# A change to a kernel

A Trainium2 kernel in raw Bass. Each change is traced through the code before it is run; then its result is given, and at the end why.

## The inputs

From the reference program:

~~~python
kernel_name = 'mk_sandwich_d1_jaxref_r4_64e541'
~~~

The reference program's inputs, by name, type and shape:

~~~text
L0_attn_x: float32 [2, 2048, 256]
L0_attn_Wq: float32 [256, 256]
L0_attn_Wk: float32 [256, 256]
L0_attn_Wv: float32 [256, 256]
L0_attn_Wo: float32 [256, 256]
L0_attn_q_norm_w: float32 [16]
L0_attn_k_norm_w: float32 [16]
L0_ffn_w1_w: float32 [1024, 256]
L0_ffn_w1_s: float32 [1024]
L0_ffn_w2_w: float32 [1024, 256]
L0_ffn_w2_s: float32 [1024]
L0_ffn_h1_w: float32 [1024, 1024]
L0_ffn_h1_s: float32 [1024]
L0_ffn_h2_w: float32 [1024, 1024]
L0_ffn_h2_s: float32 [1024]
L0_ffn_w3_w: float32 [256, 1024]
L0_ffn_w3_s: float32 [256]
~~~

## The kernel

This version passes the check below. Parts that the changes do not touch are left out, as marked.

~~~python
from contextlib import ExitStack
import numpy as np
import concourse.bass as bass
from concourse import mybir
F32 = mybir.dt.float32
F32R = mybir.dt.float32r
I32 = mybir.dt.int32
ALU = mybir.AluOpType
ACT = mybir.ActivationFunctionType
AX = mybir.AxisListType
P = 128
B, T, D = 2, 2048, 256
H, HD = 16, 16
HID = 1024
NT = B * T // P
TPB = T // P
DC = D // P
HC = HID // P
QH = 4
NU = B * H // QH
QW = 512
NQT = T // QW
KPQ = QW // P
ROWS = 4 * HD + 1
# ... lines 25 to 29 left out
NG = NT // TG
# ... lines 31 to 36 left out
class Arena:
    def __init__(self, nc, start):
        self.nc, self.at = nc, start
    def __call__(self, name, shape, dt=F32):
        t = self.nc.alloc_sbuf_tensor_at(name, shape, dt, offset=self.at)
        self.at += -(-4 * int(np.prod(shape[1:])) // 32) * 32
        return t
def at(it, per, n):
    return it * per + n
# ... lines 46 to 48 left out
def wait_apart(eng, passed, sem, value):
    eng.wait_ge(sem, value)
    eng.sem_inc(passed, 1)
class Chain:
    def __init__(self, eng, passed, sem, base=0):
        self.eng, self.passed, self.sem, self.base, self.n = eng, passed, sem, base, 0
    def __call__(self, ins):
        self.n += 1
        ins.then_inc(self.sem, 1)
        wait_apart(self.eng, self.passed, self.sem, self.base + self.n)
def ahead(it, j):
    return (it + j // TG, j % TG)
def peeled(eng, n, body):
    body(0, True, False)
    with eng.Fori(1, n - 1) as it:
        body(it, False, False)
    body(n - 1, False, True)
def score_banks():
    out = []
    for qt in reversed(range(NQT)):
        banks, k0 = [], KPQ * qt
        for h in range(QH):
            banks.append(([(k0, h, 0, 512, 0)], [0]))
        for h in range(QH):
            banks.append(([(k0 + 1, h, 128, 384, 0), (k0 + 3, h, 384, 128, 384)], [0, 384]))
        for h in range(0, QH, 2):
            banks.append(([(k0 + 2, h, 256, 256, 0), (k0 + 2, h + 1, 256, 256, 256)], [0, 256]))
        for kb in reversed(range(k0)):
            for h in range(QH):
                banks.append(([(kb, h, 0, 512, 0)], []))
        out.append((qt, banks))
    return out
def score_groups():
    pairs = {3: 2, 2: 3, 1: 1, 0: 2}
    groups = []
    for qt, banks in score_banks():
        n = pairs[qt]
# ... lines 86 to 88 left out
        for i, c in enumerate(cuts):
            groups.append((qt, banks[at_:at_ + c], i == len(cuts) - 1))
            at_ += c
# ... lines 92 to 98 stand in the diff
FIRST = {}
for _i, (_qt, _banks, _) in enumerate(GROUPS):
    for _items, _ in _banks:
        FIRST.setdefault(_items[0][0] // KPQ, _i)
LAST = {qt: i for i, (qt, _, ends) in enumerate(GROUPS) if ends}
def build(nc, x, wq, wk, wv, wo, qw, kw, cos, sin, wffn, w1s, w2s, h1s, h2s, w3s, out):
    def dram(name, shape):
# ... lines 106 to 111 stand in the diff
    with ExitStack() as top:
        g = Shared()
        g.passed = top.enter_context(nc.semaphore("passed"))
        g.kq_in = [top.enter_context(nc.semaphore(f"kq_in{i}")) for i in range(NQT)]
        arena = Arena(nc, -(-nc.sbuf_base // 32) * 32)
        g.ident = arena("ident", [P, P])
# ... lines 118 to 120 left out
        weights_at = arena.at
        work_at = weights_at + W_KEPT * W_CHUNK * 4
        g.Wr = Arena(nc, weights_at)("Wr", [P, W_CHUNKS, W_CHUNK], F32R)
        g.Wf = Arena(nc, weights_at)("Wf", [P, W_CHUNKS, W_CHUNK])
        work = Arena(nc, work_at)
# ... lines 126 to 140 stand in the diff
        def ps(name, shape):
            return ctx.enter_context(nc.psum_tensor(name, shape, F32))
        def sem(name):
            return ctx.enter_context(nc.semaphore(name))
        X = low("X", [P, NT, D])
        shift = low("shift", [B * H, T])
        W = s_("W", [P, DC, 3 * D])
        C = s_("C", [P, TPB, HD // 2])
        S = s_("S", [P, TPB, HD // 2])
        nw = s_("nw", [P, 2, HD])
        nw_raw = s_("nw_raw", [P, 2, HD])
        T1 = s_("T1", [P, TPB, 2, HD])
        T2 = s_("T2", [P, TPB, 2, HD])
        stats = s_("stats", [P, NT, 6])
        mv = s_("mv", [P, NT, 2])
        std = s_("std", [P, NT])
        rstd = s_("rstd", [P, NT])
# ... lines 158 to 160 left out
        ms = s_("ms", [P, 2, 2 * H])
        rms = s_("rms", [P, 2, 2 * H])
        ri = s_("ri", [P, 2, 2 * H])
# ... lines 164 to 167 left out
        nmr = s_("nmr", [P, NT])
        w_max = s_("w_max", [P, 2])
        w_prod = s_("w_prod", [P, 1])
        hi = low("hi", [P, 2, 4, 2 * P], F32R)
        lo = low("lo", [P, 2, 4, 2 * P], F32R)
# ... lines 173 to 176 left out
        x_in = [sem(f"x_in{i}") for i in range(4)]
        w_in = sem("w_in")
        tab_in = sem("tab_in")
# ... lines 180 to 186 stand in the diff
        norm_ready = sem("norm_ready")
        var_ready = sem("var_ready")
        std_ready = sem("std_ready")
        xn_ready = sem("xn_ready")
        xt_ready = sem("xt_ready")
        xnT_ready = sem("xnT_ready")
# ... lines 193 to 198 stand in the diff
        rb_ready = sem("rb_ready")
        ri_ready = sem("ri_ready")
        rc_ready = sem("rc_ready")
# ... lines 202 to 207 left out
        with nc.Block() as block:
            @block.sync
            def _(sp):
                for s in range(2):
                    sp.nop().then_inc(parts_out[s], 64)
                for i in range(4):
                    n = NT // 4
                    sp.dma_start(X[:, i * n:(i + 1) * n, :], xv[:, i * n:(i + 1) * n, :]).then_inc(x_in[i], 16)
                    if i == 0:
                        for j, w in enumerate((wq, wk, wv)):
                            sp.dma_start(W[:, :, j * D:(j + 1) * D],
                                         w.rearrange("(c p) n -> p c n", p=P)).then_inc(w_in, 16)
                        sp.dma_start(C[:], cos.rearrange("(t p) d -> p t d", p=P)).then_inc(tab_in, 16)
# ... lines 221 to 226 stand in the diff
                    for s in range(2):
                        for part, (buf, ready) in enumerate(((hi, hi_ready), (lo, lo_ready))):
                            sp.wait_ge(ready, at(it, TG, 2 * s + 2))
                            for qk in range(2):
                                dst = qk_parts[part, qk, it // (NG // B)].rearrange("(c p) t -> p c t", p=P)[
                                    :, :, bass.ds((it % (NG // B)) * TG * P + 2 * s * P, 2 * P)]
                                sp.dma_start(dst, buf[:, s, 2 * qk:2 * qk + 2, :].bitcast(F32)).then_inc(
                                    parts_out[s], 16)
                with sp.Fori(0, NG // B) as it:
# ... lines 236 to 247 stand in the diff
            @block.gpsimd
            def _(pool):
                pool.memset(ident[:], 0.0).then_inc(ident_ready, 1)
                pool.wait_ge(ident_ready, 1)
# ... lines 252 to 259 stand in the diff
                        pool.wait_ge(rb_ready, at(it, TG, j + 1))
                        pool.tensor_tensor(rc[:, s, :], ra[:, s, :], rb[:, s, :], ALU.add).then_inc(rc_ready, 1)
                        pool.wait_ge(rc_ready, at(it, TG, j + 1))
                        pool.wait_ge(ri_ready, at(it, TG, j + 1))
                        wait(pool, tq_ready, at(it, TG, j - 1))
                        pool.tensor_tensor(rd[:, s, :].rearrange("p (g d) -> p g d", d=HD),
                                           rc[:, s, :].rearrange("p (g d) -> p g d", d=HD),
                                           ri[:, s, :].unsqueeze(2).to_broadcast([P, 2 * H, HD]),
                                           ALU.mult).then_inc(rd_ready, 1)
                peeled(pool, NG, body)
            @block.scalar
            def _(act):
                act.wait_ge(var_ready, 1)
                nc.scalar.activation(std[:], mv[:, :, 1], ACT.Sqrt).then_inc(std_ready, 1)
                def put_xn(it, j):
                    s, t = j % 2, it * TG + j
                    wait(act, xt_ready, at(it, TG, j - 1))
                    nc.scalar.activation(xn[:, s, :], X[:, t, :], ACT.Identity, bias=nmr[:, bass.ds(t, 1)],
                                         scale=rstd[:, bass.ds(t, 1)]).then_inc(xn_ready, 1)
# ... lines 279 to 288 left out
                def body(it, first, last):
                    for j in range(TG):
                        s = j % 2
                        if not (last and j >= TG - 2):
                            put_xn(*ahead(it, j + 2))
                        if not (last and j == TG - 1):
                            put_xnT(*ahead(it, j + 1))
                        act.wait_ge(qkv_ready, at(it, TG, j + 1))
                        wait(act, ms_ready, at(it, TG, j - 1))
                        nc.scalar.activation(sq[:, s, :], p_qk[s][:], ACT.Square).then_inc(sq_ready, 1)
                        nc.scalar.copy(
                            vres[:, bass.ds((it // (NG // B)) * (H // QH), H // QH),
                                 (it % (NG // B)) * TG + j, :],
                            p_v[s][:].rearrange("p (u e) -> p u e", e=QH * HD)).then_inc(v_ready, 1)
                        act.wait_ge(ms_ready, at(it, TG, j + 1))
                        wait(act, ri_ready, at(it, TG, j - 1))
                        nc.scalar.activation(rms[:, s, :], ms[:, s, :], ACT.Sqrt).then_inc(rms_ready, 1)
                        if not (first and j < 2):
                            put_hi(*ahead(it, j - 2))
                act.wait_ge(norm_ready, 1)
# ... lines 309 to 311 left out
                peeled(act, NG, body)
                put_hi(NG - 1, TG - 2)
# ... lines 314 to 324 stand in the diff
                    for t in range(i * n, (i + 1) * n):
                        nc.vector.bn_stats(stats[:, t, :], X[:, t, :]).then_inc(dve_step, 1)
                for t in range(NT):
                    if t == 0:
                        dve.wait_ge(dve_step, NT)
                    nc.vector.bn_aggr(mv[:, t, :], stats[:, t, :]).then_inc(dve_step, 1)
# ... lines 331 to 336 stand in the diff
                half = HD // 2
                for qk in range(2):
                    for a in range(2):
                        own = nw[:, qk, a * half:(a + 1) * half].unsqueeze(1).to_broadcast([P, TPB, half])
                        other = nw[:, qk, (1 - a) * half:(2 - a) * half].unsqueeze(1).to_broadcast([P, TPB, half])
                        dst = slice(a * half, (a + 1) * half)
                        step(nc.vector.tensor_tensor(T1[:, :, qk, dst], C[:], own, ALU.mult))
# ... lines 344 to 353 stand in the diff
                step(nc.vector.tensor_scalar(w_prod[:], w_prod[:], float(HD), None, ALU.mult))
                dve.wait_ge(zeros_ready, 1)
                nc.vector.tensor_scalar(shift[:], shift[:], w_prod[0:B * H, 0:1], None,
# ... lines 357 to 364 left out
                def body(it, first, last):
                    for j in range(TG):
                        s = j % 2
                        pos = (it % (NG // B)) * TG + j
                        dve.wait_ge(sq_ready, at(it, TG, j + 1))
                        wait(dve, rms_ready, at(it, TG, j - 1))
                        nc.vector.tensor_reduce(ms[:, s, :], sq[:, s, :].rearrange("p (g d) -> p g d", d=HD),
                                                AX.X, ALU.add).then_inc(reduced, 1)
                        dve.wait_ge(reduced, at(it, TG, j + 1))
                        nc.vector.tensor_scalar(ms[:, s, :], ms[:, s, :], 1.0 / HD, RMS_EPS,
                                                ALU.mult, ALU.add).then_inc(ms_ready, 1)
                        wait(dve, rc_ready, at(it, TG, j - 1))
                        dve.wait_ge(sq_ready, at(it, TG, j + 1))
                        qk4 = p_qk[s][:].rearrange("p (k h d) -> p k h d", k=2, d=HD)
                        ra4 = ra[:, s, :].rearrange("p (k h d) -> p k h d", k=2, d=HD)
                        rb4 = rb[:, s, :].rearrange("p (k h d) -> p k h d", k=2, d=HD)
                        nc.vector.tensor_tensor(ra4, qk4, T1[:, pos].unsqueeze(2).to_broadcast([P, 2, H, HD]),
                                                ALU.mult)
                        for a in range(2):
                            ins = nc.vector.tensor_tensor(
                                rb4[:, :, :, a * half:(a + 1) * half], qk4[:, :, :, (1 - a) * half:(2 - a) * half],
                                T2[:, pos, :, a * half:(a + 1) * half].unsqueeze(2).to_broadcast([P, 2, H, half]),
                                ALU.mult)
                        ins.then_inc(rb_ready, 1)
                        dve.wait_ge(rms_ready, at(it, TG, j + 1))
                        wait(dve, rd_ready, at(it, TG, j - 1))
                        nc.vector.reciprocal(ri[:, s, :], rms[:, s, :]).then_inc(ri_ready, 1)
                        if not (first and j < 2):
                            put_lo(*ahead(it, j - 2))
                peeled(dve, NG, body)
# ... lines 395 to 397 left out
            def _(pe):
                pe.wait_ge(ident_ready, 2)
                def turn_x(it, j):
# ... lines 401 to 403 left out
                    for c in range(DC):
                        ins = pe.transpose(p_tp[s][:, c, :], xn[:, s, c * P:(c + 1) * P], ident[:])
                    ins.then_inc(xt_ready, 1)
                def turn_qk(it, j):
# ... lines 408 to 410 left out
                    for c in range(4):
                        ins = pe.transpose(p_tq[s][:, c, :], rd[:, s, c * P:(c + 1) * P], ident[:])
                    ins.then_inc(tq_ready, 1)
                def body(it, first, last):
                    for j in range(TG):
                        s = j % 2
                        if not (last and j == TG - 1):
                            turn_x(*ahead(it, j + 1))
                        pe.wait_ge(xnT_ready, at(it, TG, j + 1))
                        wait(pe, rb_ready, at(it, TG, j - 1))
                        for c in range(DC):
                            pe.matmul(p_qk[s][:], xnT[:, s, c, :], W[:, c, 0:2 * D], start=(c == 0),
                                      stop=(c == DC - 1))
                        wait(pe, v_ready, at(it, TG, j - 1))
                        for c in range(DC):
                            ins = pe.matmul(p_v[s][:], xnT[:, s, c, :], W[:, c, 2 * D:3 * D], start=(c == 0),
                                            stop=(c == DC - 1))
                        ins.then_inc(qkv_ready, 1)
                        if not (first and j < 2):
                            turn_qk(*ahead(it, j - 2))
# ... lines 431 to 443 left out
def load_shift(sp, neg_max, QT, u, piece, landed):
    src = neg_max.rearrange("(u o h) t -> u o h t", h=QH, o=1)[u, :, :, piece * QW:(piece + 1) * QW]
    sp.dma_start(QT[4 * HD:ROWS, :, piece * QW:(piece + 1) * QW].bitcast(F32), src).then_inc(landed, 16)
def rowmax(nc, g, s_, qk_parts, neg_max):
    QT, KT, ident, passed = g.QT, g.KT, g.ident, g.passed
    with ExitStack() as ctx:
        def sem(name):
            return ctx.enter_context(nc.semaphore(name))
# ... lines 452 to 454 left out
        mx = s_("mx", [P, QH * TPB])
        neg = s_("neg", [QH * TPB, P], F32R)
# ... lines 457 to 466 left out
        NR = QH * TPB
        NLOAD = 8 * NQT * 16
        def unbounded(eng):
            return eng.If(eng.value_load(g.qk_small[0:1, 0:1], min_val=0, max_val=1) == 0)
        with nc.Block() as block:
            @block.sync
            def _(sp):
                with unbounded(sp):
                    for piece in range(NQT):
                        load_quad_piece(sp, qk_parts, QT, KT, 0, piece, loaded)
                    with sp.Fori(0, NU) as u:
                        wait_apart(sp, passed, turned, u + 1)
                        for piece in range(NQT):
                            load_quad_piece(sp, qk_parts, QT, KT, (u + 1) % NU, piece, loaded)
                        wait_apart(sp, passed, neg_ready, u + 1)
                        sp.dma_start(neg_max.rearrange("(u h) (t p) -> u (h t) p", h=QH, p=P)[u],
                                     neg[:].bitcast(F32)).then_inc(neg_out, 16)
                    sp.wait_ge(neg_out, NU * 16)
                    sp.wait_ge(loaded, (NU + 1) * NLOAD)
# ... lines 486 to 493 left out
            def _(pe):
                with unbounded(pe):
                    pe.wait_ge(consts_r, 2)
                    with pe.Fori(0, NU) as u:
                        pe.wait_ge(loaded, at(u, NLOAD, NLOAD))
                        for n in range(NR):
                            h, qb = n // TPB, n % TPB
# ... lines 501 to 503 left out
                            q = QT[0:4 * HD, h, qb * P:(qb + 1) * P]
                            for k0 in range(0, keys - P, QW):
                                k1 = min(k0 + QW, keys - P)
                                pe.matmul(buf[:, k0:k1], q, KT[0:4 * HD, h, k0:k1], start=True, stop=True)
                            pe.matmul(buf[:, keys - P:keys], q, KT[0:4 * HD, h, keys - P:keys], start=True, stop=False)
                            pe.matmul(buf[:, keys - P:keys], ident_r[:], future[:], start=False,
                                      stop=True).then_inc(rows_ready, 1)
                        wait_apart(pe, passed, mx_ready, at(u, NR, NR + 2))
                        pe.transpose(p_s[0][0:NR, 0:P], mx[:], ident[:]).then_inc(turned, 1)
                        pe.wait_ge(neg_ready, u + 1)
            @block.vector
            def _(dve):
                with unbounded(dve):
                    dve.wait_ge(consts, 2)
                    nc.vector.tensor_copy(future[:], future_f[:]).then_inc(consts_r, 1)
                    nc.vector.tensor_copy(ident_r[:], ident[:]).then_inc(consts_r, 1)
                    dve.nop().then_inc(mx_ready, 2)
                    with dve.Fori(0, NU) as u:
                        for n in range(NR):
                            keys = (n % TPB + 1) * P
                            dve.wait_ge(rows_ready, at(u, NR, n + 1))
                            nc.vector.tensor_reduce(mx[:, n:n + 1], p_s[n % 2][:, 0:keys], AX.X,
                                                    ALU.max).then_inc(mx_ready, 1)
# ... lines 527 to 533 stand in the diff
            return ctx.enter_context(nc.semaphore(name))
# ... lines 535 to 546 stand in the diff
        probs_ready = sem("probs_ready")
        masked = sem("masked")
        probs_used = sem("probs_used")
        o_copied = sem("o_copied")
        den_ready = sem("den_ready")
        rden_ready = sem("rden_ready")
        o_ready = sem("o_ready")
        o_out = [sem(f"o_out{i}") for i in range(2)]
        NDMA = 9 * 16
        with nc.Block() as block:
            @block.sync
            def _(sp):
                for s in range(2):
                    sp.nop().then_inc(o_out[s], 64)
# ... lines 561 to 567 stand in the diff
                            wait_apart(sp, passed, scores_ready, at(u, NGR, LAST[piece] + 1))
                            load_quad_piece(sp, qk_parts, QT, KT, u + 1, piece, kq_in[piece])
                            load_shift(sp, neg_max, QT, u + 1, piece, kq_in[piece])
                        if i == 1 and not last:
                            wait_apart(sp, passed, w_step, at(u, 3, 3))
                            sp.dma_start(staged[:], wffn[u + 1]).then_inc(w_in, 16)
                        wait_apart(sp, passed, o_ready, at(u, NQT, i + 1))
                        for h in range(QH):
# ... lines 576 to 582 stand in the diff
                    sp.wait_ge(o_out[s], (NU * NQT // 2 + 1) * 64)
            @block.gpsimd
# ... lines 585 to 591 stand in the diff
                def mask(buf, kinds):
                    b0 = 0
                    while b0 < len(kinds):
# ... lines 595 to 602 left out
                        if tri:
                            ins = nc.gpsimd.affine_select(out=v, in_=v, compare_op=ALU.is_ge, fill=0.0, base=0,
                                                          pattern=[[0, v.shape[1]], [1, P]],
# ... lines 606 to 612 stand in the diff
                            n += 1
                            wait_apart(pool, passed, probs_ready, at(u, NGR, i + 1 + 2))
# ... lines 615 to 628 stand in the diff
                with act.Fori(0, NU) as u:
                    for i, (qt, banks, ends) in enumerate(GROUPS):
                        n = len(banks) * QW
                        act.wait_ge(scores_ready, at(u, NGR, i + 1))
                        act.wait_ge(probs_used, at(u, NGR, i + 1))
                        nc.scalar.activation(probs[i % NPB][:, 0:n], p_s[i % 2][:, 0:n],
                                             ACT.Exp).then_inc(probs_ready, 1)
            @block.tensor
            def _(pe):
                pe.nop().then_inc(probs_used, NPB)
                def scores(u, i):
                    qt, banks, _ = GROUPS[i]
                    for piece in range(NQT):
                        if i == FIRST[piece]:
                            pe.wait_ge(kq_in[piece], at(u, NDMA, NDMA))
                    pe.wait_ge(probs_ready, at(u, NGR, i + 1))
                    for n, (items, _) in enumerate(banks):
                        for kb, h, q0, w, c in items:
                            ins = pe.matmul(p_s[i % 2][:, n * QW + c:n * QW + c + w],
                                            KT[:, h, kb * P:(kb + 1) * P],
                                            QT[:, h, qt * QW + q0:qt * QW + q0 + w],
                                            start=True, stop=True)
                    ins.then_inc(scores_ready, 1)
                def values(u, i):
                    qt, banks, ends = GROUPS[i]
                    order = NQT - 1 - qt
                    if i == 0 or GROUPS[i - 1][0] != qt:
                        pe.wait_ge(o_copied, at(u, NQT, order + 1))
                    if qt == NQT - 1:
                        piece = min(kb for items, _ in banks for kb, *_ in items) // KPQ
                        pe.wait_ge(v_in, at(u, NQT, NQT - piece))
                    pe.wait_ge(probs_ready, at(u, NGR, i + 1 + 2))
                    if HAS_TRI[i]:
                        pe.wait_ge(masked, at(u, NMASK, sum(HAS_TRI[:i + 1])))
                    for n, (items, _) in enumerate(banks):
                        for kb, h, q0, w, c in items:
                            ins = pe.matmul(p_o[order % 2][h * STRIP:(h + 1) * STRIP, q0:q0 + w],
                                            V[:, kb, h, :], probs[i % NPB][:, n * QW + c:n * QW + c + w],
                                            start=(kb == KPQ * qt), stop=(kb == (0 if qt else 3)),
                                            skip_group_check=True)
                    ins.then_inc(probs_used, 1)
                def body(u, first, last):
                    for i in range(NGR):
                        if i + 2 < NGR:
# ... lines 673 to 686 stand in the diff
                def round_weights(u):
                    dve.wait_ge(w_in, at(u, 16, 16))
                    nc.vector.tensor_copy(g.Wr[:, u, :], staged[:]).then_inc(w_step, 1)
# ... lines 690 to 693 left out
                    nc.vector.tensor_reduce(g.w_diff[:, bass.ds(u, 1)], staged[:], AX.X, ALU.max,
                                            apply_absolute_value=True).then_inc(w_step, 1)
                with dve.Fori(0, NU) as u:
                    for i, qt in enumerate(reversed(range(NQT))):
                        dve.wait_ge(probs_used, at(u, NGR, LAST[qt] + 1 + NPB))
                        nc.vector.tensor_copy(o_sb[i % 2][:], p_o[i % 2][:]).then_inc(o_copied, 1)
# ... lines 700 to 709 stand in the diff
    ident, passed = g.ident, g.passed
    N_LATE = W_CHUNKS - W_KEPT
    with ExitStack() as ctx:
        def sem(name):
            return ctx.enter_context(nc.semaphore(name))
        Wo = s_("Wo", [P, DC, D])
        X = s_("X_again", [P, NT, D])
# ... lines 717 to 721 left out
        mv = s_("mv2", [P, 2, TG, 2])
# ... lines 723 to 743 left out
        std_ready = sem("std_m")
# ... lines 745 to 749 left out
        NCH = X2_STEP + TG + TG + 1
        with nc.Block() as block:
            @block.sync
            def _(sp):
                sp.nop().then_inc(stored, 32)
                sp.dma_start(Wo[:], wo.rearrange("(c p) n -> p c n", p=P)).then_inc(wo_in, 16)
                def load(turn):
                    sp.dma_start(at_in[:], attn_t[turn // (NG // B)].rearrange("(c p) t -> p c t", p=P)[
                        :, :, bass.ds((turn % (NG // B)) * QW, QW)]).then_inc(attn_in, 16)
                load(0)
                sp.dma_start(X[:], x.rearrange("(t p) d -> p t d", p=P)).then_inc(x_in, 16)
                for i in range(N_LATE):
                    sp.dma_start(staged[:, i, :], wffn[W_KEPT + i]).then_inc(w_in, 16)
                with sp.Fori(0, NG) as it:
                    wait_apart(sp, passed, y_ready, at(it, TG, TG))
                    load((it + 1) % NG)
                    wait_apart(sp, passed, step_m, at(it, NCH, X2_STEP))
                    sp.dma_start(x2_s.rearrange("(g t) p d -> g p t d", t=TG)[it], x2[:]).then_inc(stored, 16)
                    wait_apart(sp, passed, xfT_ready, at(it, TG, TG))
                    sp.dma_start(xf_t.rearrange("(c p) t -> p c t", p=P)[:, :, bass.ds(it * QW, QW)],
# ... lines 770 to 773 left out
            def _(pe):
                pe.wait_ge(wo_in, 16)
                with pe.Fori(0, NG) as it:
# ... lines 777 to 783 left out
                    for j in range(TG):
                        for c in range(DC):
                            ins = pe.transpose(p_x[j][:, c, :], xf[:, j, c * P:(c + 1) * P], ident[:])
# ... lines 787 to 798 left out
            def _(act):
# ... lines 800 to 802 left out
                with act.Fori(0, NG) as it:
                    for k in range(2):
                        act.wait_ge(var_ready, at(it, 2, k + 1))
                        nc.scalar.activation(sd[:, k], mv[:, k, :, 1], ACT.Sqrt).then_inc(std_ready, 1)
# ... lines 807 to 811 left out
            def _(dve):
                dve.wait_ge(x_in, 16)
                with dve.Fori(0, NG) as it:
                    step = Chain(dve, passed, step_m, at(it, NCH, 0))
# ... lines 816 to 822 left out
                    dve.wait_ge(std_ready, at(it, 2, 1))
# ... lines 824 to 837 left out
                    dve.wait_ge(std_ready, at(it, 2, 2))
# ... lines 839 to 852 left out
def ffn(nc, g, s_, wffn, w1s, w2s, h1s, h2s, w3s, x2_s, xf_t, out):
    passed = g.passed
    with ExitStack() as ctx:
        def sem(name):
            return ctx.enter_context(nc.semaphore(name))
# ... lines 858 to 864 left out
        mv = s_("mv3", [P, TG, 2])
# ... lines 866 to 896 left out
        std_ready = sem("std_f")
        ob_ready = sem("ob_ready")
        out_done = sem("out_done")
        NCH = TG + TG + 1 + TG
# ... lines 901 to 916 left out
        with nc.Block() as block:
            @block.sync
            def _(sp):
# ... lines 920 to 930 left out
                with sp.If(sp.value_load(g.w_exact[0:1, 0:1], min_val=0, max_val=1) == 0):
                    for i in range(W_CHUNKS):
                        sp.dma_start(g.Wf[:, i, :], wffn[i]).then_inc(w_in[max(0, (i + 1) // 4)], 16)
# ... lines 934 to 937 left out
                def body(it, first):
                    wait_apart(sp, passed, pe_ready, at(it, USES, 2 * HC))
                    load_xf((it + 1) % NG)
                    if not first:
                        wait_apart(sp, passed, ob_ready, it)
                        store(it - 1)
                        load_x2(it)
# ... lines 945 to 1016 left out
            def _(act):
                act.nop().then_inc(h23_ready, 2 * HC)
                act.wait_ge(s_in, 5 * 16)
                def tail(turn):
                    act.wait_ge(var_ready, turn + 1)
                    nc.scalar.activation(sd[:], mv[:, :, 1], ACT.Sqrt).then_inc(std_ready, 1)
                def program(exact):
                    def body(it, first):
                        for m in range(HC):
                            n = 2 * m
                            act.wait_ge(pe_ready, at(it, USES, n + 1))
                            act.wait_ge(h1_ready, at(it, HC, m + 1))
                            nc.scalar.activation(gate[m % 2][:], bank[n % NBK][:], ACT.Silu,
                                                 scale=S[:, 0, m:m + 1]).then_inc(gate_ready, 1)
                        if not first:
                            tail(it - 1)
                        for layer, whole_out in ((2, hb), (3, ha)):
                            for m in range(HC):
                                n = layer * HC + m
                                k = (layer - 1) * HC + m
                                act.wait_ge(pe_ready, at(it, USES, n + 1))
                                if exact:
                                    act.wait_ge(parts_ready, at(it, NPARTS, 2 * k + 2))
                                dst = temp[k % NT_][:] if exact else whole_out[:, m, :]
                                nc.scalar.activation(dst, bank[n % NBK][:], ACT.Gelu,
                                                     scale=S[:, layer, m:m + 1]).then_inc(h23_ready, 1)
# ... lines 1043 to 1048 left out
            def _(dve):
# ... lines 1050 to 1066 left out
                def tail(turn):
                    step = Chain(dve, passed, step_f, at(turn, NCH, 0))
# ... lines 1069 to 1073 left out
                    nc.vector.tensor_scalar(mv[:, :, 1], mv[:, :, 1], LN_EPS, None, ALU.add).then_inc(var_ready, 1)
                    dve.wait_ge(std_ready, turn + 1)
# ... lines 1076 to 1085 left out
                def program(exact):
                    if exact:
                        split_input(0)
                    def body(it, first):
                        for m in range(HC):
                            n = 2 * m + 1
                            dve.wait_ge(pe_ready, at(it, USES, n + 1))
                            dve.wait_ge(gate_ready, at(it, HC, m + 1))
                            if exact:
                                dve.wait_ge(parts_ready, at(it, NPARTS, 2 * m + 2))
                            dst = temp[m % NT_][:] if exact else ha[:, m, :]
                            nc.vector.scalar_tensor_tensor(out=dst, in0=bank[n % NBK][:], scalar=S[:, 1, m:m + 1],
                                                           in1=gate[m % 2][:], op0=ALU.mult,
                                                           op1=ALU.mult).then_inc(h1_ready, 1)
                            if exact:
                                dve.wait_ge(h1_ready, at(it, HC, 2 + m + 1))
                                split(it, m, ha_s, m)
                        if not first:
                            tail(it - 1)
                        if exact:
                            for layer, dst in ((2, hb_s), (3, ha_s)):
                                for m in range(HC):
                                    dve.wait_ge(h23_ready, at(it, 2 * HC, 2 * HC + (layer - 2) * HC + m + 1))
                                    split(it, (layer - 1) * HC + m, dst, m)
                                if layer == 2:
                                    split_input(it + 1)
                        for j in range(TG):
                            n = 4 * HC + j
                            dve.wait_ge(pe_ready, at(it, USES, n + 1))
                            nc.vector.tensor_tensor(y[:, j], bank[n % NBK][:, 0:D], S3[:], ALU.mult).then_inc(y_ready, 1)
# ... lines 1116 to 1150 left out
~~~

## The check

Each version is built for the chip and then run in the instruction-level simulator with its race detector on. The run must end, and the outputs must be finite and agree with the reference within bounds. A version can fail by a data race, a semaphore race, a deadlock, NaN or inf, wrong values, a read of memory that it has not written, or a refusal by the build. The simulator fills memory that was never written with NaN and refuses most reads of bytes that still belong to an earlier tile. The race detector takes semaphore waits and drains, with what follows from them, as order. Queue order serves between TensorE's matmuls and transposes, except in the row-tile case below; on another engine it does not order a compute instruction's write after an earlier compute instruction's read, whatever the distance. It also counts as data races, when nothing orders them, two engines on one PSUM bank and 32-partition quadrant, reads included; two matmuls from different row tiles of one tiling mode into one bank and quadrant; and two Pool instructions in which different Q7 cores both read or both write the same 16 partitions, the cores being counted from each operand's start partition. A wait on an engine's compute instruction covers its earlier compute instructions. Most reads of SBUF or PSUM bytes last written under another tensor's name are refused, padding included.

## Change 1, to the kernel above

~~~diff
--- before.py
+++ after.py
@@ -92,7 +92,8 @@
     return groups
 GROUPS = score_groups()
 NGR = len(GROUPS)
-NPB = 3
+NPB = 6
+LAG = 2
 assert NGR % NPB == 0
 HAS_TRI = [any(tri for _, tri in banks) for _, banks, _ in GROUPS]
 NMASK = sum(HAS_TRI)
@@ -106,6 +107,7 @@
         return nc.dram_tensor(name, shape, F32, kind="Internal").ap()
     qk_parts = dram("qk_parts", [2, 2, B, H * HD, T])
     neg_max = dram("neg_max", [B * H, T])
+    v_second = dram("v_second", [H // QH, P, TPB * QH * HD])
     attn_t = dram("attn_t", [B, H * HD, T])
     x2_s = dram("x2_s", [NT, P, D])
     xf_t = dram("xf_t", [D, B * T])
@@ -126,15 +128,17 @@
         g.QT = work("QT", [P, QH, T], F32R)
         g.KT = work("KT", [P, QH, T], F32R)
         g.V = work("V", [P, TPB, QH, STRIP])
+        second_at = work.at + NU // B * TPB * QH * HD * 4
         g.vres = work("vres", [P, NU, TPB, QH * HD])
         rest_at = work.at
-        prep(nc, g, Arena(nc, weights_at), Arena(nc, rest_at), x, wq, wk, wv, qw, kw, cos, sin, qk_parts, neg_max)
+        prep(nc, g, Arena(nc, weights_at), Arena(nc, rest_at), x, wq, wk, wv, qw, kw, cos, sin, qk_parts, neg_max,
+             v_second)
         rowmax(nc, g, Arena(nc, weights_at), qk_parts, neg_max)
-        attention(nc, g, Arena(nc, rest_at), wffn, qk_parts, neg_max, attn_t)
+        attention(nc, g, Arena(nc, second_at), wffn, qk_parts, neg_max, v_second, attn_t)
         after = Arena(nc, weights_at + W_CHUNKS * W_CHUNK * 4)
         mix(nc, g, after, x, wo, wffn, attn_t, x2_s, xf_t)
         ffn(nc, g, Arena(nc, weights_at + W_CHUNKS * W_CHUNK * 4), wffn, w1s, w2s, h1s, h2s, w3s, x2_s, xf_t, out)
-def prep(nc, g, low, high, x, wq, wk, wv, qw, kw, cos, sin, qk_parts, neg_max):
+def prep(nc, g, low, high, x, wq, wk, wv, qw, kw, cos, sin, qk_parts, neg_max, v_second):
     ident, vres, passed = g.ident, g.vres, g.passed
     with ExitStack() as ctx:
         s_ = high
@@ -180,7 +184,7 @@
         ident_ready = sem("ident_ready")
         zeros_ready = sem("zeros_ready")
         pads_ready = sem("pads_ready")
-        dve_pad = sem("dve_pad")
+        ones_in = sem("ones_in")
         shift_ready = sem("shift_ready")
         shift_out = sem("shift_out")
         dve_step = sem("dve_step")
@@ -193,6 +197,7 @@
         qkv_ready = sem("qkv_ready")
         sq_ready = sem("sq_ready")
         v_ready = sem("v_ready")
+        v_out = sem("v_out")
         reduced = sem("reduced")
         ms_ready = sem("ms_ready")
         rms_ready = sem("rms_ready")
@@ -221,6 +226,9 @@
                         sp.dma_start(S[:], sin.rearrange("(t p) d -> p t d", p=P)).then_inc(tab_in, 16)
                         sp.dma_start(nw_raw[:, 0, :], qw.partition_broadcast(P)).then_inc(tab_in, 16)
                         sp.dma_start(nw_raw[:, 1, :], kw.partition_broadcast(P)).then_inc(tab_in, 16)
+                sp.wait_ge(pads_ready, 3)
+                sp.dma_start(g.KT[4 * HD:ROWS, :, :].bitcast(F32),
+                             g.V[0:QH].rearrange("h k n e -> h (k n e)")).then_inc(ones_in, 16)
                 sp.wait_ge(shift_ready, 1)
                 sp.dma_start(neg_max, shift[:]).then_inc(shift_out, 16)
                 def parts(it):
@@ -236,12 +244,15 @@
                     parts(it)
                 for s in range(2):
                     sp.wait_ge(parts_out[s], (NG // B + 1) * 64)
-                sp.wait_ge(pads_ready, 1)
-                sp.wait_ge(dve_pad, 3)
+                sp.wait_ge(ones_in, 16)
                 for piece in reversed(range(NQT)):
                     load_quad_piece(sp, qk_parts, g.QT, g.KT, 0, piece, g.kq_in[piece])
                 with sp.Fori(NG // B, NG) as it:
                     parts(it)
+                sp.wait_ge(v_ready, NT)
+                sp.dma_start(v_second.rearrange("u p e -> p u e"),
+                             vres[:, H // QH:NU].rearrange("p u k e -> p u (k e)")).then_inc(v_out, 16)
+                sp.wait_ge(v_out, 16)
                 for s in range(2):
                     sp.wait_ge(parts_out[s], (NG + 1) * 64)
                 sp.wait_ge(shift_out, 16)
@@ -252,8 +263,9 @@
                 pool.affine_select(out=ident[:], in_=ident[:], compare_op=ALU.not_equal, fill=1.0, base=0,
                                    pattern=[[-1, P]], channel_multiplier=1).then_inc(ident_ready, 1)
                 pool.memset(shift[:], 0.0).then_inc(zeros_ready, 1)
-                pool.wait_ge(zeros_ready, 1)
                 pool.memset(g.V[:], 1.0).then_inc(pads_ready, 1)
+                pool.memset(g.KT[:].bitcast(F32), 0.0).then_inc(pads_ready, 1)
+                pool.memset(g.QT[:].bitcast(F32), 0.0).then_inc(pads_ready, 1)
                 def body(it, first, last):
                     for j in range(TG):
                         s = j % 2
@@ -314,11 +326,6 @@
                 put_hi(NG - 1, TG - 1)
             @block.vector
             def _(dve):
-                pad = slice(4 * HD, P)
-                nc.vector.memset(g.QT[pad, :, :].bitcast(F32), 0.0).then_inc(dve_pad, 1)
-                nc.vector.memset(g.KT[pad, :, :].bitcast(F32), 0.0).then_inc(dve_pad, 1)
-                dve.wait_ge(dve_pad, 2)
-                nc.vector.memset(g.KT[4 * HD:ROWS, :, :].bitcast(F32), 1.0).then_inc(dve_pad, 1)
                 for i in range(4):
                     n = NT // 4
                     dve.wait_ge(x_in[i], 16)
@@ -331,6 +338,10 @@
                 dve.wait_ge(dve_step, 2 * NT)
                 nc.vector.tensor_scalar(mv[:, :, 1], mv[:, :, 1], LN_EPS, None, ALU.add).then_inc(var_ready, 1)
                 step = Chain(dve, passed, dve_step, 2 * NT)
+                dve.wait_ge(std_ready, 1)
+                step(nc.vector.reciprocal(rstd[:], std[:]))
+                nc.vector.scalar_tensor_tensor(out=nmr[:], in0=mv[:, :, 0], scalar=-1.0, in1=rstd[:],
+                                               op0=ALU.mult, op1=ALU.mult).then_inc(norm_ready, 1)
                 dve.wait_ge(tab_in, 64)
                 step(nc.vector.tensor_scalar(nw[:, 0, :], nw_raw[:, 0, :], HD ** -0.5, None, ALU.mult))
                 step(nc.vector.tensor_copy(nw[:, 1, :], nw_raw[:, 1, :]))
@@ -344,10 +355,6 @@
                         step(nc.vector.scalar_tensor_tensor(out=T2[:, :, qk, dst], in0=S[:],
                                                             scalar=1.0 if a else -1.0, in1=other,
                                                             op0=ALU.mult, op1=ALU.mult))
-                dve.wait_ge(std_ready, 1)
-                step(nc.vector.reciprocal(rstd[:], std[:]))
-                nc.vector.scalar_tensor_tensor(out=nmr[:], in0=mv[:, :, 0], scalar=-1.0, in1=rstd[:],
-                                               op0=ALU.mult, op1=ALU.mult).then_inc(norm_ready, 1)
                 step(nc.vector.tensor_reduce(w_max[:], nw[:], AX.X, ALU.max, apply_absolute_value=True))
                 step(nc.vector.tensor_tensor(w_prod[:], w_max[:, 0:1], w_max[:, 1:2], ALU.mult))
                 step(nc.vector.tensor_scalar(g.qk_small[:], w_prod[:], MAX_SCORE / HD, None, ALU.is_le))
@@ -527,7 +534,7 @@
                         dve.wait_ge(turned, u + 1)
                         nc.vector.tensor_scalar(neg[:], p_s[0][0:NR, 0:P], -1.0, None, ALU.mult).then_inc(neg_ready, 1)
                         dve.wait_ge(neg_out, at(u, 16, 16))
-def attention(nc, g, s_, wffn, qk_parts, neg_max, attn_t):
+def attention(nc, g, s_, wffn, qk_parts, neg_max, v_second, attn_t):
     QT, KT, V, vres, kq_in, passed = g.QT, g.KT, g.V, g.vres, g.kq_in, g.passed
     with ExitStack() as ctx:
         def sem(name):
@@ -535,12 +542,12 @@
         probs = [s_(f"probs{i}", [P, 3 * QW]) for i in range(NPB)]
         o_sb = [s_(f"o_sb{i}", [P, QW]) for i in range(2)]
         den = s_("den", [P, QW])
-        rden = s_("rden", [P, QW])
         staged = s_("staged", [P, W_CHUNK])
         o_norm = [s_(f"o_norm{i}", [P, QW]) for i in range(2)]
         p_s = [ctx.enter_context(nc.psum_tensor(f"p_sc{i}", [P, 3 * QW], F32)) for i in range(2)]
         p_o = [ctx.enter_context(nc.psum_tensor(f"p_o{i}", [P, QW], F32)) for i in range(2)]
         w_in = sem("w_staged")
+        v_loaded = sem("v_loaded")
         w_step = sem("w_step")
         v_in = sem("v_in")
         scores_ready = sem("scores_ready")
@@ -561,7 +568,7 @@
                 for piece in reversed(range(NQT)):
                     load_shift(sp, neg_max, QT, 0, piece, kq_in[piece])
                 sp.dma_start(staged[:], wffn[0]).then_inc(w_in, 16)
-                def body(u, last):
+                def body(u, last, load_v=False):
                     b, quad = u // (H // QH), u % (H // QH)
                     for i, piece in enumerate(reversed(range(NQT))):
                         if not last:
@@ -576,7 +583,12 @@
                             sp.dma_start(attn_t[b].rearrange("(q h d) t -> q h d t", h=QH, d=HD)[
                                 quad, h, :, piece * QW:(piece + 1) * QW],
                                 o_norm[i % 2][h * STRIP:h * STRIP + HD, :]).then_inc(o_out[i % 2], 16)
-                with sp.Fori(0, NU - 1) as u:
+                    if load_v:
+                        wait_apart(sp, passed, v_in, at(u, NQT, NQT))
+                        sp.dma_start(vres[:, u].rearrange("p k e -> p (k e)"), v_second[u]).then_inc(v_loaded, 16)
+                with sp.Fori(0, H // QH) as u:
+                    body(u, False, load_v=True)
+                with sp.Fori(H // QH, NU - 1) as u:
                     body(u, False)
                 body(NU - 1, True)
                 for s in range(2):
@@ -585,7 +597,7 @@
             def _(pool):
                 def put_v(u, piece):
                     nc.gpsimd.tensor_copy(V[:, piece * KPQ:(piece + 1) * KPQ, :, 0:HD],
-                                          vres[:, u, piece * KPQ:(piece + 1) * KPQ, :].rearrange(
+                                          vres[:, u % (H // QH), piece * KPQ:(piece + 1) * KPQ, :].rearrange(
                                               "p k (h d) -> p k h d", d=HD)).then_inc(v_in, 1)
                 for piece in reversed(range(NQT)):
                     put_v(0, piece)
@@ -606,7 +618,7 @@
                                                           channel_multiplier=-1)
                         b0 = m
                     return ins
-                def body(u, last):
+                def body(u, last, second):
                     n = 0
                     for i, (qt, banks, ends) in enumerate(GROUPS):
                         if HAS_TRI[i]:
@@ -615,14 +627,18 @@
                             mask(probs[i % NPB], [tuple(tri) for _, tri in banks]).then_inc(masked, 1)
                             if not HAS_TRI[(i + 1) % NGR] or GROUPS[(i + 1) % NGR][0] != qt:
                                 if not last and qt < NQT - 1:
-                                    pool.wait_ge(probs_used, at(u, NGR, LAST[qt + 1] + 1 + NPB))
+                                    wait_apart(pool, passed, probs_used, at(u, NGR, LAST[qt + 1] + 1 + NPB))
+                                    if second:
+                                        pool.wait_ge(v_loaded, at(u, 16, 32 - (H // QH) * 16))
                                     put_v(u + 1, qt + 1)
                     if not last:
                         pool.wait_ge(probs_used, at(u, NGR, LAST[0] + 1 + NPB))
                         put_v(u + 1, 0)
-                with pool.Fori(0, NU - 1) as u:
-                    body(u, False)
-                body(NU - 1, True)
+                with pool.Fori(0, H // QH - 1) as u:
+                    body(u, False, False)
+                with pool.Fori(H // QH - 1, NU - 1) as u:
+                    body(u, False, True)
+                body(NU - 1, True, False)
             @block.scalar
             def _(act):
                 act.nop().then_inc(probs_ready, 2)
@@ -673,14 +689,15 @@
                             scores(u, i + 2)
                         elif not last:
                             scores(u + 1, i + 2 - NGR)
-                        if i >= 1:
-                            values(u, i - 1)
+                        if i >= LAG:
+                            values(u, i - LAG)
                         elif not first:
-                            values(u - 1, NGR - 1)
+                            values(u - 1, NGR + i - LAG)
                 scores(0, 0)
                 scores(0, 1)
                 peeled(pe, NU, body)
-                values(NU - 1, NGR - 1)
+                for i in range(LAG):
+                    values(NU - 1, NGR - LAG + i)
             @block.vector
             def _(dve):
                 dve.nop().then_inc(o_copied, 2)
@@ -700,10 +717,10 @@
                         wait_apart(dve, passed, o_copied, at(u, NQT, i + 1 + 2))
                         nc.vector.stream_shuffle(den[:], o_sb[i % 2][:], [HD] * STRIP).then_inc(den_ready, 1)
                         dve.wait_ge(den_ready, at(u, NQT, i + 1))
-                        nc.vector.reciprocal(rden[:], den[:]).then_inc(rden_ready, 1)
+                        nc.vector.reciprocal(den[:], den[:]).then_inc(rden_ready, 1)
                         dve.wait_ge(rden_ready, at(u, NQT, i + 1))
                         dve.wait_ge(o_out[i % 2], at(u, 128, 64 * (i // 2) + 64))
-                        nc.vector.tensor_tensor(o_norm[i % 2][:], o_sb[i % 2][:], rden[:], ALU.mult).then_inc(o_ready, 1)
+                        nc.vector.tensor_tensor(o_norm[i % 2][:], o_sb[i % 2][:], den[:], ALU.mult).then_inc(o_ready, 1)
                         if i == 0:
                             round_weights(u)
 def mix(nc, g, s_, x, wo, wffn, attn_t, x2_s, xf_t):
~~~

### Trace

1. The hunks, in order.
   - NPB goes from 3 to 6, and LAG = 2 is added.
   - DRAM `v_second` [4,128,4096/4=1024] is added. `second_at` puts attention's arena over vres units 4..7.
   - `dve_pad` goes; `ones_in` and `v_out` come.
   - SP copies ones from V to KT row 64 and stores `v_second`. Pool takes over the QT/KT memsets and loses its `zeros_ready` wait.
   - The rstd/nmr block moves ahead of the tables.
   - `rden` goes and den is inverted in place.
   - `v_loaded` is added, with SP reloads of vres[:, u] for u = 0..3, and put_v indexes `u % 4`.
   - Pool loops are split 0..2, 3..6, 7. PE values lag by two groups.

2. NPB: banks per qt are 10+16·qt: 58, 42, 26, 10. With 2, 3, 1, 2 pairs the groups number 20, 15, 9, 4, so NGR = 48 and 48 % 6 = 0. The prefill `probs_used, NPB` is 6. Exp i waits for i+1, that is values(i-6) done, which is the previous owner of slot i % 6.

3. Does LAG = 2 deadlock? PE at trip i issues scores(i+2), needing `probs_ready` i+3, which is exp i under the prefill of 2. It then issues values(i-2). Exp i needs only values(i-6), which PE issued at trip i-4. At u+1, trips 0 and 1 run values(u,46) and values(u,47); the trip-1 scores(u+1,3) needs exp(u+1,1), which needs values(u,43), issued in unit u. After the last unit the tail runs 46 and 47. No cycle on PE.

4. Pool inside that ring: after the last triangular group of qt = 2, Pool waits for values through LAST[3] = 19, none of which needs a later mask. At the unit's end it waits for values(u,47), which PE reaches at u+1 trip 1; values(u+1,0), needing the next mask, comes at trip 2. SP's `o_ready` for the last strip also needs values(u,47), but the next unit's four pieces are loaded ahead of that wait. The ring moves.

5. p_o: values of a new qt wait `o_copied` at order+1 with a prefill of 2, so a bank is reused only after its copy two strips earlier. DVE copies after `probs_used` LAST+1+6, using the new NPB. These lines keep PE and DVE apart.

6. Space: three more probs are 3·6144 = 18432 bytes; rden returns 2048; net 16384. `second_at` starts NU//B·TPB·QH·HD·4 = 4·16·64·4 = 16384 bytes past the vres start, and vres is 32768 bytes, so the arena starts 16384 lower and ends at the same byte as before.

7. Are vres units 4..7 saved before probs covers them? SP waits `v_ready` NT = 32, stores vres[:, 4:8] as [128,4,1024], and waits `v_out` 16 before leaving prep. Units 0..3 stay under the name vres, and `u % 4` reads only those.

8. Ones: Pool memsets V, KT and QT, each incrementing `pads_ready`; SP waits 3, the full count. Source V[0:4] is 4 partitions of 16·4·32 = 2048 ones if STRIP is 32 (its line is left out, though the shuffle of 32 entries fits). Destination KT[64:65] is [1,4,2048] against [4,2048]: equal elements, different rank. Whether the builder insists on rank is not shown. `load_quad_piece` follows `ones_in` 16, so it follows all pads. V is next written by put_v, after SP has waited `ones_in` in the prep block.

9. Removed waits: `zeros_ready` on Pool stood between memsets of shift and V, distinct tensors starting at partition 0. DVE still waits `zeros_ready`. Old pad ordering is replaced by `pads_ready` and `ones_in`. The moved block waits `std_ready`, and `step` waits for rstd before nmr reads it; the Chain count continues from 2·NT.

10. den in place: the reciprocal waits `den_ready`, the multiply waits `rden_ready`. The next shuffle overwrites den after the multiply read it. Queue order would not serve, but `wait_apart(dve, passed, o_copied, ...)` waits on a tensor_copy issued after that multiply, and such a wait covers earlier instructions. Ordered.

11. Reload write: `wait_apart(sp, passed, v_in, at(u, NQT, NQT))` is 4u+4: unit 0 gives 4, the initial four put_v; unit 3 gives 16. Pool's reads of vres[:, u] are therefore complete before the DMA writes it. The write after read is closed.

12. Reload read: `v_loaded` gains 16 per reload and nothing else. The Pool wait is `at(u, 16, 32 - (H // QH) * 16)` = 16u-32: 16 at u=3, 32 at u=4, 64 at u=6. The counts match reload 0, 0..1, and so on. But can other increments satisfy 16? SP issues reload 0 at the end of unit 0, reload 1 at the end of unit 1, reload 2 at the end of unit 2. Between them SP waits `scores_ready`, `w_step`, `o_ready`, `v_in`; none follows from reload 0's completion. The only wait on `v_loaded` is Pool's, first at u=3.

13. So at that wait three DMAs may be incrementing one semaphore. The Trainium skill's DMA page says each DMA's 16 is made of engine completions that finish independently, completion is not FIFO per issuing engine, and two DMAs in flight on one semaphore let a wait pass on the later one's increments. With `v_loaded >= 16`, parts of reloads 1 and 2 can stand in for reload 0. In time reload 0 landed a whole unit earlier, so values would be right, but no wait orders it.

14. Other DMA semaphores for contrast: `w_in` is reissued only after `w_step`, which follows DVE's wait on the previous 16; `kq_in` for u+1 is issued after `scores_ready`, which follows PE's wait on u. `v_loaded` lacks such a link. The later wait of 64 at u=6 covers all four, but 16, 32 and 48 do not cover all that may be outstanding: at u=4, reload 3 was issued at the end of SP's unit 3 and can be in flight beside reloads 0..2.

15. Weighing: ring, space and den hold. The rank of the ones copy is an open build question. The `v_loaded` fault stands on every schedule in which reload 1 is issued before Pool's u=3 wait, which the program forces by its own dependencies. The forecast is a semaphore race at that wait; the same missing order leaves put_v(4, ·) reading vres[:, 0] without a proven end of reload 0, as a second description.

Verdict before the run: it fails with a semaphore race (chance of passing: 17 in 100).

### Result

The version passed the check.

## Why change 1 passed

A near version read memory that it had not written, or went out of bounds:

~~~text
RuntimeError: Attempt to read data for sbuf tensor vres_59 (id: 16) accessed memory that's potentially conflicting with
  - vall_58 (line 41, 
~~~

From that version to this one:

~~~diff
--- before.py
+++ after.py
@@ -129,16 +129,16 @@
         g.KT = work("KT", [P, QH, T], F32R)
         g.V = work("V", [P, TPB, QH, STRIP])
-        vres_at, rest_at = work.at, work.at + NU * TPB * QH * HD * 4
-        g.vall = Arena(nc, vres_at)("vall", [P, NU, TPB, QH * HD])
-        g.vres = work("vres", [P, H // QH, TPB, QH * HD])
+        second_at = work.at + NU // B * TPB * QH * HD * 4
+        g.vres = work("vres", [P, NU, TPB, QH * HD])
+        rest_at = work.at
         prep(nc, g, Arena(nc, weights_at), Arena(nc, rest_at), x, wq, wk, wv, qw, kw, cos, sin, qk_parts, neg_max,
              v_second)
         rowmax(nc, g, Arena(nc, weights_at), qk_parts, neg_max)
-        attention(nc, g, work, wffn, qk_parts, neg_max, v_second, attn_t)
+        attention(nc, g, Arena(nc, second_at), wffn, qk_parts, neg_max, v_second, attn_t)
         after = Arena(nc, weights_at + W_CHUNKS * W_CHUNK * 4)
         mix(nc, g, after, x, wo, wffn, attn_t, x2_s, xf_t)
         ffn(nc, g, Arena(nc, weights_at + W_CHUNKS * W_CHUNK * 4), wffn, w1s, w2s, h1s, h2s, w3s, x2_s, xf_t, out)
 def prep(nc, g, low, high, x, wq, wk, wv, qw, kw, cos, sin, qk_parts, neg_max, v_second):
-    ident, vall, passed = g.ident, g.vall, g.passed
+    ident, vres, passed = g.ident, g.vres, g.passed
     with ExitStack() as ctx:
         s_ = high
@@ -252,5 +252,5 @@
                 sp.wait_ge(v_ready, NT)
                 sp.dma_start(v_second.rearrange("u p e -> p u e"),
-                             vall[:, H // QH:NU].rearrange("p u k e -> p u (k e)")).then_inc(v_out, 16)
+                             vres[:, H // QH:NU].rearrange("p u k e -> p u (k e)")).then_inc(v_out, 16)
                 sp.wait_ge(v_out, 16)
                 for s in range(2):
@@ -310,5 +310,5 @@
                         nc.scalar.activation(sq[:, s, :], p_qk[s][:], ACT.Square).then_inc(sq_ready, 1)
                         nc.scalar.copy(
-                            vall[:, bass.ds((it // (NG // B)) * (H // QH), H // QH),
+                            vres[:, bass.ds((it // (NG // B)) * (H // QH), H // QH),
                                  (it % (NG // B)) * TG + j, :],
                             p_v[s][:].rearrange("p (u e) -> p u e", e=QH * HD)).then_inc(v_ready, 1)
~~~

The easiest place to break was storage shared by two tensors. The check states the rule: most reads of SBUF or PSUM bytes last written under another tensor's name are refused. In the near version ScalarE wrote V under `vall`, while a separate `vres` was laid at the same start. The message names that pair, with `vres_59` the one read. Likely the first such read is the opening `put_v(0, piece)`, before any reload had written `vres`.

Now one tensor, `g.vres = work("vres", [P, NU, TPB, QH * HD])`, takes prep's copy, the `v_second` store, the reloads and every `put_v` read. Attention's arena starts at `second_at`, 16384 bytes in, so its buffers cover only units 4 to 7. Prep saves those first, with `sp.wait_ge(v_out, 16)`, and `u % (H // QH)` confines later reads to units 0 to 3.

The shared count `v_loaded` also holds. Pool's first wait on it, at u=3, follows group 19's values. Those need key piece 1, which SP loads in unit 2 after `w_step` 9. That follows `w_in` 48, reached by the `staged` DMA issued after reload 0. By the Trainium skill's DMA page a semaphore increment lands after earlier writes of the same SDMA engine. If both transfers use all 16 engines (likely: 128 partitions), reload 0 has landed. Whether the checker reasons this way is not shown.

On a chip. No chip run of this version is shown, and a pass in the simulator leaves that open.

The trace in hindsight. Step 13 went wrong with "no wait orders it", after step 12 had dismissed SP's waits with "none follows from reload 0's completion". Neither step followed `w_step` back to the DMA behind it. The printed `wait_apart(sp, passed, w_step, at(u, 3, 3))` in SP's unit 2 asks for 9. DVE reaches that only after `w_in` 48, whose last 16 come from the `staged` DMA sent in unit 1, behind reload 0 on SP's queue. Key pieces 1 and 0 for unit 3 are issued after that wait, and `pool.wait_ge(v_loaded, ...)` comes after values that need them.

Step 13 cited the shared-semaphore hazard without the same page's strongly ordered increment. Reload 2 also cannot be in flight beside reload 0, because SP issues it after `w_step` 9. Step 14 quoted the `w_in`/`w_step` link yet said `v_loaded` "lacks such a link"; its u=4 worry closes the same way one unit later. Step 15 repeats the error. Step 7 did close the naming risk, briefly. Step 8's rank question is answered by the build passing.

To carry over. When several DMAs share one semaphore with intermediate waits, follow other full-count waits on DMAs issued later from the same queue, and check the engine counts, before calling the count unordered. When a buffer is split or overlaid, check that each read uses the name that last wrote the bytes.
